# A change to a kernel

A Trainium2 kernel in raw Bass. Each change is traced through the code before it is run; then its result is given, and at the end why.

## The inputs

From the reference program:

~~~python
kernel_name = 'mk_gnn_resnorm_d2_gnn_r32_b40e53'
~~~

The reference program's inputs, by name, type and shape:

~~~text
x: float32 [1250, 512]
src: int32 [20000]
dst: int32 [20000]
edge_attr_32: float32 [20000, 32]
edge_attr_4: float32 [20000, 4]
L0_gnn_W: float32 [512, 512]
L0_gnn_b: float32 [512]
L0_gnn_a: float32 [1024, 1]
L1_gnn_W_pre0: float32 [128, 128]
L1_gnn_b_pre0: float32 [128]
L1_gnn_W_pre1: float32 [128, 128]
L1_gnn_W_nd0: float32 [128, 128]
L1_gnn_b_nd0: float32 [128]
L1_gnn_W_nd1: float32 [128, 128]
L1_gnn_W_g1: float32 [256, 256]
L1_gnn_b_g1: float32 [256]
L1_gnn_W_g2: float32 [256, 256]
L1_gnn_b_g2: float32 [256]
L1_gnn_W_f1: float32 [32, 32]
L1_gnn_W_f2: float32 [32, 512]
L1_gnn_W_s1: float32 [384, 32]
L1_gnn_W_s2: float32 [32, 512]
L1_gnn_W_o0: float32 [128, 128]
L1_gnn_b_o0: float32 [128]
L1_gnn_W_o1: float32 [128, 128]
~~~

## The kernel

This version passes the check below. Parts that the changes do not touch are left out, as marked.

~~~python
import numpy as np
import concourse.bass as bass
from concourse import mybir
from contextlib import ExitStack
F32 = mybir.dt.float32
F32R = mybir.dt.float32r
I32 = mybir.dt.int32
BF16 = mybir.dt.bfloat16
ALU = mybir.AluOpType
ACT = mybir.ActivationFunctionType
AX = mybir.AxisListType
N, D, E = 1250, 512, 20000
MUL, HID, EA, SH = 128, 32, 32, 4
P = 128
NB = -(-N // P)
NPAD = NB * P
LASTN = N - (NB - 1) * P
EP = 125
EC = E // EP
GE = 2 * P
NG = (E + NB * (GE - 1)) // GE
NT = 2 * NG
assert NG % 4 == 0
ROW = EA + SH + 2
IL, JD = EA + SH, EA + SH + 1
XT = D + 2
TC, ONE = D, D + 1
TW = D + 3 * MUL
R = 4
SLOPE = 0.1
EPS = 1e-5
NS = 4
def build(nc, x, src, dst, edge_rows, W, b, a, W_pre0, b_pre0, W_pre1, W_nd0, b_nd0, W_nd1, W_g1, b_g1,
          W_g2, b_g2, W_f1, W_f2, W_s1, W_s2, W_o0, b_o0, W_o1, out):
    ctx = ExitStack()
    with ctx:
        def sb(name, shape, dt=F32, scope=ctx):
            return scope.enter_context(nc.sbuf_tensor(name, shape, dt))
        def sem(name):
            return ctx.enter_context(nc.semaphore(name))
        slots_d = nc.dram_tensor("slots_d", [P * NT, ROW], F32, kind="Internal").ap()
        xt_d = nc.dram_tensor("xt_d", [NPAD, XT], F32, kind="Internal").ap()
        tab_d = nc.dram_tensor("tab_d", [NPAD, TW], F32, kind="Internal").ap()
        ident = sb("ident", [P, P])
# ... lines 45 to 47 left out
        iota = sb("iota", [P, P])
# ... lines 49 to 74 left out
        ring = sb("ring", [P, R * 2 * TW])
        er = ring[0:EP, 0:EC * ROW].rearrange("p (c w) -> p c w", w=ROW)
        xg = ring[:, 0:R * 2 * XT].rearrange("p (r k w) -> p r k w", r=R, k=2)
        xj = ring[:, :].rearrange("p (r k w) -> p r k w", r=R, k=2)
        ed = sb("ed", [P, R, 2, ROW])
# ... lines 80 to 119 left out
        ps = ctx.enter_context(nc.psum_tensor("ps", [P, 8, 512], F32))
# ... lines 121 to 137 left out
        vn = [0]
        def link(eng, ins):
            vn[0] += 1
            ins.then_inc(vc, 1)
            eng.wait_ge(vc, vn[0])
        with nc.Block() as block:
            loads = [0]
            @block.sync
            def _(sp):
                sp.dma_start(si[:, 0, :], src.rearrange("(p c) -> p c", p=EP)).then_inc(in_e, 16)
                sp.dma_start(si[:, 1, :], dst.rearrange("(p c) -> p c", p=EP)).then_inc(in_e, 16)
                sp.wait_ge(consts, 1)
                sp.dma_start(xt[:, 0:NB - 1, 0:D], x[0:(NB - 1) * P, :].rearrange("(b p) n -> p b n", p=P)).then_inc(in_x, 16)
                sp.dma_start(xt[0:LASTN, NB - 1, 0:D], x[(NB - 1) * P:N, :]).then_inc(in_x, 16)
                sp.dma_start(er, edge_rows.rearrange("(p c) w -> p c w", p=EP)).then_inc(in_er, 16)
                sp.wait_ge(fill_ready, 1)
                sd = slots_d.rearrange("(p t) w -> p t w", p=P)
                for c in range(NT // 22):
                    sp.dma_start(sd[:, 22 * c:22 * c + 22, :], fill[:, :, :]).then_inc(filled, 16)
                sp.wait_ge(filled, 16 * (NT // 22))
                sp.wait_ge(xt_ready, 1)
                sp.dma_start(xt_d.rearrange("(b p) n -> p b n", p=P), xt[:, :, :]).then_inc(xt_out, 16)
                sp.wait_ge(xt_out, 16)
            @block.scalar
            def _(act):
                def load(dst_, src_):
                    loads[0] += 1
                    act.dma_start(dst_, src_).then_inc(in_w, 16)
                load(W_sb[:, :, :], W.rearrange("(c p) n -> p c n", p=P))
                load(a_bc[:, :, :].rearrange("p c n -> p (c n)"), a.rearrange("n o -> (o n)").partition_broadcast(P))
                load(b_bc[:, :], b.partition_broadcast(P))
                load(bnd_bc[:, :], b_nd0.partition_broadcast(P))
                load(bo_bc[:, :], b_o0.partition_broadcast(P))
                load(bpre[:, :], b_pre0.rearrange("(p o) -> p o", o=1))
                for c in range(2):
                    load(bg1[:, c:c + 1], b_g1[P * c:P * c + P].rearrange("(p o) -> p o", o=1))
                    load(bg2[:, c:c + 1], b_g2[P * c:P * c + P].rearrange("(p o) -> p o", o=1))
                for d_, s_ in ((wpre0, W_pre0), (wpre1, W_pre1), (wnd0, W_nd0), (wnd1, W_nd1), (wo0, W_o0), (wo1, W_o1), (wf1, W_f1)):
                    load(d_[:, :], s_)
                load(wg1[:, :, :], W_g1.rearrange("(c p) n -> p c n", p=P))
                load(wg2[:, :, :], W_g2.rearrange("(c p) n -> p c n", p=P))
                load(ws1[:, :, :], W_s1.rearrange("(c p) n -> p c n", p=P))
                for q in range(4):
                    load(wfull[32 * q:32 * q + 32, 0, :], W_s2)
                    load(wfull[32 * q:32 * q + 32, 1, :], W_f2)
                act.wait_ge(in_w, 16 * loads[0])
                act.wait_ge(wabc_ready, 1)
                act.activation(wa_bc[:, :, :], ps[:, 0:2, :], ACT.Copy).then_inc(wabc_ready, 1)
                act.wait_ge(sbc_ready, 1)
                act.activation(s_bc[:, :, :].rearrange("p b n -> p (b n)"),
                               ps[:, 2:5, :].rearrange("p b n -> p (b n)")[:, 0:NB * P], ACT.Copy).then_inc(sbc_ready, 1)
            NLOADS = 28
            @block.gpsimd
            def _(g):
                g.memset(xt[:, NB - 1, :], 0.0).then_inc(consts, 1)
                g.iota(iota_i[:, :], [[1, P]], base=0, channel_multiplier=0).then_inc(pool_c, 1)
                g.memset(ident[:, :], 0.0).then_inc(pool_c, 1)
                g.memset(ones[:, :], 1.0).then_inc(pool_c, 1)
                g.memset(fill[:, :, :], 0.0).then_inc(pool_c, 1)
                g.wait_ge(pool_c, 4)
                g.tensor_copy(iota[:, :], iota_i[:, :]).then_inc(pool_c, 1)
                g.affine_select(out=ident[:, :], in_=ident[:, :], compare_op=ALU.not_equal, fill=1.0, base=0,
                                pattern=[[-1, P]], channel_multiplier=1).then_inc(pool_c, 1)
                g.affine_select(out=below[:, :], in_=ones[:, :], compare_op=ALU.is_gt, fill=0.0, base=0,
                                pattern=[[1, P]], channel_multiplier=-1).then_inc(pool_c, 1)
                g.memset(fill[:, :, IL], -1.0).then_inc(fill_ready, 1)
                g.memset(odd32[:, :], 0.0).then_inc(pool_c, 1)
                g.memset(upper[:, :], 0.0).then_inc(pool_c, 1)
                g.memset(half[:, :], 0.5).then_inc(pool_c, 1)
                g.memset(epsc[:, :], EPS).then_inc(pool_c, 1)
                g.memset(ones10[:, :], 1.0).then_inc(pool_c, 1)
                g.memset(acc[:, :, :], 0.0).then_inc(pool_c, 1)
                g.wait_ge(pool_c, 13)
                g.affine_select(out=acc[:, NB - 1, D:D + 1], in_=acc[:, NB - 1, D:D + 1], compare_op=ALU.is_gt, fill=1.0,
                                base=LASTN, pattern=[[0, 1]], channel_multiplier=-1).then_inc(pool_c, 1)
# ... lines 213 to 288 left out
            def _(pe):
                pe.wait_ge(pool_c, 14)
                pe.wait_ge(rowtot_ready, 1)
                pe.matmul(ps[:, 5, 0:NB], ones[0:EP, :], rowtot[:, :], start=True, stop=True)
                pe.matmul(ps[0:EP, 6, 0:NB], below[0:EP, 0:EP], rowtot[:, :], start=True, stop=True).then_inc(base_ready, 1)
                pe.wait_ge(wa_ready, 1)
                for h in range(2):
                    for c in range(4):
                        mm = pe.matmul(ps[:, h, P * c:P * c + P], wa[:, c, h:h + 1].to_broadcast([P, P]), ident[:, :],
                                       start=True, stop=True)
                mm.then_inc(wabc_ready, 1)
                pe.wait_ge(score_ready, 1)
                for q in range(NB):
                    mm = pe.matmul(ps[:, 2 + q // 4, P * (q % 4):P * (q % 4) + P],
                                   score[:, 0, q:q + 1].to_broadcast([P, P]), ident[:, :], start=True, stop=True)
                mm.then_inc(sbc_ready, 1)
# ... lines 305 to 308 left out
        with nc.Block() as block:
            @block.vector
            def _(v):
                def batch(c, h, guard):
                    if guard is not None:
                        v.wait_ge(scattered[h], guard)
                    v.tensor_scalar(stage[:, h, :, :].bitcast(I32), er[:, bass.ds(c, NS), :].bitcast(I32), 0, None, ALU.bitwise_or)
                    v.tensor_copy(stage_pos[:, h, :], rowpos[:, bass.ds(c, NS)]).then_inc(staged, 1)
                batch(0, 0, None)
                batch(NS, 1, None)
                with v.Fori(1, EC // (2 * NS)) as i:
                    for h in range(2):
                        batch(i * (2 * NS) + h * NS, h, i * (16 * NS))
            @block.gpsimd
            def _(g):
                with g.Fori(0, EC // (2 * NS)) as i:
                    for h in range(2):
                        g.wait_ge(staged, i * 2 + (h + 1))
                        g.sem_inc(issue, 1)
                        for k in range(NS):
                            g.indirect_dma_start(slots_d[:, :], bass.IndirectOffsetOnAxis(ap=stage_pos[:, h, k:k + 1], axis=0),
                                                 stage[:, h, k, :], None).then_inc(scattered[h], 16)
                for h in range(2):
                    g.wait_ge(scattered[h], 16 * NS * (EC // (2 * NS)))
# ... lines 333 to 349 left out
        acc_done = sem("acc_done")
        issue1 = sem("issue1")
        def pipelined(eng, *stages):
            for i in range(2 * R):
                for lag, step in stages:
                    if i >= lag:
                        step(i - lag, (i - lag) % R, (i - lag) // R + 1)
            with eng.Fori(0, (NG - 2 * R) // R) as j:
                for c in range(R):
                    for lag, step in stages:
                        g0 = 2 * R + c - lag
                        step(j * R + g0, g0 % R, j + (g0 // R + 1))
            for i in range(NG, NG + max(lag for lag, _ in stages)):
                for lag, step in stages:
                    if i - lag < NG:
                        step(i - lag, (i - lag) % R, (i - lag) // R + 1)
        def first(g, m):
            return isinstance(g, int) and g < m
        with nc.Block() as block:
            @block.sync
            def _(sp):
                def load(g, r, n):
                    if not first(g, R):
                        sp.wait_ge(a_done, g - (R - 1))
                    sp.dma_start(ed[:, r, :, :], sd2[:, bass.ds(g * 2, 2), :]).then_inc(ed_in[r], 16)
                pipelined(sp, (0, load))
            @block.gpsimd
            def _(gp):
                def gather(g, r, n):
                    if not first(g, R):
                        gp.wait_ge(row_done, g - (R - 1))
                        gp.sem_inc(issue1, 1)
                    gp.wait_ge(ed_in[r], n * 16)
                    gp.sem_inc(issue1, 1)
                    for k in range(2):
                        gp.indirect_dma_start(xg[:, r, k, :], None, xt_d[:, :],
                                              bass.IndirectOffsetOnAxis(ap=ed[:, r, k, JD:JD + 1].bitcast(I32), axis=0))\
                          .then_inc(xg_in[r], 16)
                pipelined(gp, (0, gather))
            @block.vector
            def _(v):
                def early(g, r, n):
                    blk_r = v.value_load(gblk[0:1, bass.ds(g, 1)], min_val=0, max_val=NB - 1)
                    v.wait_ge(ed_in[r], n * 16)
                    for k in range(2):
                        ins = v.scalar_tensor_tensor(junk2[:, k, :], iota[:, :], ed[:, r, k, IL:IL + 1],
                                                     s_bc[:, bass.ds(blk_r, 1), :].rearrange("p b n -> p (b n)"),
                                                     ALU.is_equal, ALU.mult, accum_out=sv[:, r, k:k + 1])
                    ins.then_inc(s_done, 1)
                    v.wait_ge(s_done, g + 1)
                    v.wait_ge(xg_in[r], n * 32)
                    v.tensor_tensor(z[:, r, :], sv[:, r, :], xg[:, r, :, TC], ALU.add).then_inc(z_done, 1)
                    v.wait_ge(z_done, g + 1)
                    v.scalar_tensor_tensor(zl[:, r, :], z[:, r, :], SLOPE, z[:, r, :], ALU.mult, ALU.max).then_inc(zl_done, 1)
                def late(g, r, n):
                    v.wait_ge(e_done, g + 1)
                    for k in range(2):
                        ins = v.tensor_scalar(aw[:, r, k, :], iota[:, :], ed[:, r, k, IL:IL + 1], ev[:, r, k:k + 1],
                                              ALU.is_equal, ALU.mult)
                    ins.then_inc(a_done, 1)
                def later(g, r, n):
                    blk_r = v.value_load(gblk[0:1, bass.ds(g, 1)], min_val=0, max_val=NB - 1)
                    v.wait_ge(row_done, g + 1)
                    u = r % 2
                    if not first(g, 1):
                        v.wait_ge(acc_done, g)
                    dst_ = acc[:, bass.ds(blk_r, 1), :].rearrange("p b n -> p (b n)")
                    v.tensor_tensor(dst_, dst_, ps[:, 2 * u:2 * u + 2, :].rearrange("p b n -> p (b n)")[:, 0:D + 1],
                                    ALU.add).then_inc(acc_done, 1)
                pipelined(v, (0, early), (1, late), (2, later))
            @block.scalar
            def _(act):
                def body(g, r, n):
                    act.wait_ge(zl_done, g + 1)
                    act.activation(ev[:, r, :], zl[:, r, :], ACT.Exp).then_inc(e_done, 1)
                pipelined(act, (0, body))
            @block.tensor
            def _(pe):
                def body(g, r, n):
                    u = r % 2
                    pe.wait_ge(a_done, g + 1)
                    if not first(g, 2):
                        pe.wait_ge(acc_done, g - 1)
                    for k in range(2):
                        pe.matmul(ps[:, 2 * u, :], aw[:, r, k, :], xg[:, r, k, 0:D], start=(k == 0), stop=(k == 1))
                        mm = pe.matmul(ps[:, 2 * u + 1, 0:1], aw[:, r, k, :], xg[:, r, k, ONE:ONE + 1],
                                       start=(k == 0), stop=(k == 1))
                    mm.then_inc(row_done, 1)
                pipelined(pe, (0, body))
# ... lines 439 to 464 left out
        VN, AN, PN = 20, 9, 8
        def pair_psum(k0, n):
            return ps[:, k0:k0 + n, :]
        with nc.Block() as block:
            @block.vector
            def _(v):
                link(v, v.tensor_tensor(xt[:, :, 0:D], xt[:, :, 0:D], b_bc[:, :].unsqueeze(1).to_broadcast([P, NB, D]), ALU.add))
                with v.Fori(0, NB // 2) as q:
                    vb = q * VN
                    step = [0]
                    def done(ins):
                        step[0] += 1
                        ins.then_inc(q_v, 1)
                    def own():
                        v.wait_ge(q_v, vb + step[0])
                    two = bass.ds(q * 2, 2)
                    done(v.tensor_scalar(rcp[:, :], acc[:, two, D], 1.0, None, ALU.mult))
# ... lines 482 to 610 left out
            def _(sp):
                with sp.Fori(0, NB // 2) as q:
                    sp.wait_ge(q_v, q * VN + 19)
                    sp.dma_start(tab_d[bass.ds(q * GE, GE), :].rearrange("(k p) w -> p k w", p=P), tabrow[:, :, :]).then_inc(tab_out, 16)
                sp.wait_ge(tab_out, 16 * (NB // 2))
            @block.gpsimd
            def _(gp):
                gp.wait_ge(tab_out, 16 * (NB // 2))
                gp.memset(acc[:, :, :], 0.0)
        nodes.close()
        sweep2 = ExitStack()
        oh = sb("oh", [P, R, 2, P], scope=sweep2)
        shr = sb("shr", [P, R, 2, SH], scope=sweep2)
        ohT = sb("ohT", [P, 2, GE], F32R, scope=sweep2)
        eaT = sb("eaT", [HID, 2, GE], scope=sweep2)
        P0c = sb("P0c", [P, 2, P], scope=sweep2)
        prod = sb("prod", [P, 2, 3 * MUL], scope=sweep2)
        ipT = sb("ipT", [P, GE], scope=sweep2)
        lx = sb("lx", [P, 512], scope=sweep2)
        sp_ = sb("sp_", [P, 512], scope=sweep2)
        sph = sb("sph", [P, 512], F32R, scope=sweep2)
        hcomb = sb("hcomb", [P, 2, 512], F32R, scope=sweep2)
        S_sb = sb("S_sb", [P, 2, D], scope=sweep2)
        wv = sb("wv", [P, 2, D], scope=sweep2)
        t1 = sb("t1", [P, 2, P], scope=sweep2)
        dd = sb("dd", [P, 3, 2, P], scope=sweep2)
        bb = sb("bb", [P, 2, P], scope=sweep2)
        cc = sb("cc", [P, 2, 3 * P], scope=sweep2)
        msg = W_sb[:, :, :].rearrange("p (u k) n -> p u k n", u=2)
        ed2 = [sem(f"ed2_{r}") for r in range(R)]
        xj_in = [sem(f"xj_in{r}") for r in range(R)]
        issue2 = sem("issue2")
        oh_ready = sem("oh_ready")
        tr_ready = sem("tr_ready")
# ... lines 645 to 660 left out
        f_ready = sem("f_ready")
        w_done = sem("w_done")
        c_done = sem("c_done")
        lv = sem("lv")
        msg_ready = sem("msg_ready")
        sum_ready = sem("sum_ready")
        acc2_done = sem("acc2_done")
        LV = 4
        psT, psH, psS, psF, psA = ps[:, 0, :], ps[:, 3, :], ps[:, 4, :], ps[:, 5:7, :], ps[:, 7, :]
        def after(eng, s_, count):
            if not (isinstance(count, int) and count <= 0):
                eng.wait_ge(s_, count)
        with nc.Block() as block:
            @block.sync
            def _(sp):
                def load(g, r, n):
                    if not first(g, R):
                        sp.wait_ge(prod_ready, g - (R - 1))
                    sp.dma_start(ed[:, r, :, :], sd2[:, bass.ds(g * 2, 2), :]).then_inc(ed2[r], 16)
                pipelined(sp, (0, load))
            @block.gpsimd
            def _(gp):
                def gather(g, r, n):
                    if not first(g, R):
                        gp.wait_ge(msg_ready, g - (R - 1))
                        gp.sem_inc(issue2, 1)
                    gp.wait_ge(ed2[r], n * 16)
                    gp.sem_inc(issue2, 1)
                    for k in range(2):
                        gp.indirect_dma_start(xj[:, r, k, :], None, tab_d[:, :],
                                              bass.IndirectOffsetOnAxis(ap=ed[:, r, k, JD:JD + 1].bitcast(I32), axis=0))\
                          .then_inc(xj_in[r], 16)
                def vectors(g, r, n):
                    gp.wait_ge(w_done, g + 1)
                    for k in range(2):
                        ins = gp.tensor_tensor(cc[:, k, :].rearrange("p (m n) -> p m n", m=3),
                                               xj[:, r, k, P:D].rearrange("p (m n) -> p m n", m=3),
                                               wv[:, k, P:2 * P].unsqueeze(1).to_broadcast([P, 3, P]), ALU.mult)
                    ins.then_inc(c_done, 1)
                pipelined(gp, (0, gather), (3, vectors))
            @block.tensor
            def _(pe):
                def turn_rows(g, r, n):
                    pe.wait_ge(oh_ready, g + 1)
                    after(pe, ipT_ready, g)
                    after(pe, eaT_ready, g)
                    for k in range(2):
                        pe.transpose(psT[:, P * k:P * k + P], oh[:, r, k, :], ident[:, :])
                    for k in range(2):
                        mm = pe.transpose(psT[0:EA, GE + P * k:GE + P * k + P], ed[:, r, k, 0:EA], ident[:, :])
                    mm.then_inc(tr_ready, 1)
                def sources(g, r, n):
                    u = r % 2
                    blk_r = pe.value_load(gblk[0:1, bass.ds(g, 1)], min_val=0, max_val=NB - 1)
                    pe.wait_ge(ohT_ready, g + 1)
                    after(pe, prod_ready, g)
                    for k in range(2):
                        for part, tab in enumerate((p1h, p1l)):
                            mm = pe.matmul(ps[:, 1 + k, 0:3 * MUL], ohT[:, u, P * k:P * k + P],
                                           tab[:, bass.ds(blk_r, 1), :].rearrange("p b n -> p (b n)"),
                                           start=(part == 0), stop=(part == 1))
                    mm.then_inc(pi_ready, 1)
                def inner(g, r, n):
                    pe.wait_ge(prod_ready, g + 1)
                    pe.wait_ge(eaT_ready, g + 1)
                    for k in range(2):
                        for c in range(3):
                            mm = pe.matmul(psT[:, P * k:P * k + P], prod[:, k, P * c:P * c + P], ident[:, :], is_transpose=True,
                                           start=(c == 0), stop=(c == 2))
                    mm.then_inc(ip_ready, 1)
                def hidden(g, r, n):
                    u = r % 2
                    pe.wait_ge(ipT_ready, g + 1)
                    pe.wait_ge(p0c_ready, g + 1)
                    after(pe, sp_done, g)
                    pe.matmul(psH[:, 0:GE], ws1c[:, :, :].rearrange("p q h -> p (q h)"), ipT[:, :], start=True, stop=False)
                    pe.matmul(psH[:, 0:GE], P0c[:, u, :], ohT[:, u, :].bitcast(F32), start=False, stop=True)
                    pe.matmul(psH[:, GE:512], wf1r[:, :, :].rearrange("p q h -> p (q h)"), eaT[:, u, :],
                              start=True, stop=True).then_inc(hid_ready, 1)
                def factors0(g, r, n):
                    u = r % 2
                    pe.wait_ge(comb_ready, g + 1)
                    after(pe, s_copied, g * 2)
                    pe.matmul(psS, hcomb[:, u, 0:P], wstack[:, 0, :], start=True, stop=True).then_inc(s_ready, 1)
                    after(pe, w_done, g)
                    for k in range(2):
                        mm = pe.matmul(psF[:, k, :], hcomb[:, u, GE + P * k:GE + P * k + P], wstack[:, 1, :], start=True, stop=True)
                    mm.then_inc(f_ready, 1)
                def factors1(g, r, n):
                    u = r % 2
                    pe.wait_ge(s_copied, g * 2 + 1)
                    pe.matmul(psS, hcomb[:, u, P:GE], wstack[:, 0, :], start=True, stop=True).then_inc(s_ready, 1)
                def sums(g, r, n):
                    u = r % 2
                    pe.wait_ge(msg_ready, g + 1)
                    after(pe, acc2_done, g)
                    for k in range(2):
                        mm = pe.matmul(psA, oh[:, r, k, :], msg[:, u, k, :], start=(k == 0), stop=(k == 1))
                    mm.then_inc(sum_ready, 1)
                pipelined(pe, (3, factors0), (1, inner), (3, factors1), (4, sums), (0, turn_rows), (1, hidden), (0, sources))
            @block.scalar
            def _(act):
                def factor_out(g, r, n):
                    for k in range(2):
                        act.wait_ge(s_ready, g * 2 + (k + 1))
                        if k == 0:
                            after(act, w_done, g)
                        act.activation(S_sb[:, k, 0:GE], psS[:, 0:GE], ACT.Copy, scale=shr[:, r, k, 0:1])
                        act.activation(S_sb[:, k, GE:512], psS[:, GE:512], ACT.Copy).then_inc(s_copied, 1)
                def inner_out(g, r, n):
                    act.wait_ge(ip_ready, g + 1)
                    after(act, hid_ready, g)
                    act.activation(ipT[:, :], psT[:, 0:GE], ACT.Copy).then_inc(ipT_ready, 1)
                def rows_out(g, r, n):
                    u = r % 2
                    act.wait_ge(tr_ready, g + 1)
                    after(act, hid_ready, g - 1)
                    act.activation(ohT[:, u, :], psT[:, 0:GE], ACT.Copy).then_inc(ohT_ready, 1)
                    act.activation(eaT[:, u, :], psT[0:EA, GE:512], ACT.Copy).then_inc(eaT_ready, 1)
                def node_part(g, r, n):
                    u = r % 2
                    blk_r = act.value_load(gblk[0:1, bass.ds(g, 1)], min_val=0, max_val=NB - 1)
                    act.activation(P0c[:, u, :], P0[:, bass.ds(blk_r, 1), :].rearrange("p b n -> p (b n)"), ACT.Copy).then_inc(p0c_ready, 1)
                def log_part(g, r, n):
                    act.wait_ge(hid_ready, g + 1)
                    after(act, sp_done, g)
                    act.activation(lx[:, :], psH, ACT.Abs).then_inc(abs_done, 1)
                    act.wait_ge(abs_done, g + 1)
                    act.activation(lx[:, :], lx[:, :], ACT.Exp, scale=-1.0).then_inc(exp_done, 1)
                    act.wait_ge(exp_done, g + 1)
                    act.activation(lx[:, :], lx[:, :], ACT.Ln, scale=0.5, bias=half[:, 0:1]).then_inc(ln_done, 1)
                def high_part(g, r, n):
                    act.wait_ge(sp_done, g + 1)
                    after(act, comb_ready, g)
                    act.activation(sph[:, :], sp_[:, :], ACT.Copy, scale=odd32[:, 0:1]).then_inc(sph_done, 1)
                act.preload_act_table_set("natural_log_exp_and_others")
                pipelined(act, (3, factor_out), (1, inner_out), (2, high_part), (0, node_part), (0, rows_out), (1, log_part))
            @block.vector
            def _(v):
                def sh(r, k, m):
                    return shr[:, r, k, m:m + 1]
                def one_hot(g, r, n):
                    v.wait_ge(ed2[r], n * 16)
                    after(v, sum_ready, g - (R - 1))
                    v.tensor_copy(shr[:, r, :, :], ed[:, r, :, EA:EA + SH])
                    for k in range(2):
                        ins = v.tensor_scalar(oh[:, r, k, :], iota[:, :], ed[:, r, k, IL:IL + 1], None, ALU.is_equal)
                    ins.then_inc(oh_ready, 1)
                def products(g, r, n):
                    v.wait_ge(xj_in[r], n * 32)
                    v.wait_ge(pi_ready, g + 1)
                    after(v, ip_ready, g)
                    v.tensor_tensor(prod[:, :, :], ps[:, 1:3, 0:3 * MUL], xj[:, r, :, D:TW], ALU.mult).then_inc(prod_ready, 1)
                def split(g, r, n):
                    u = r % 2
                    v.wait_ge(sph_done, g + 1)
                    after(v, f_ready, g - 1)
                    after(v, s_ready, g * 2 - 2)
                    v.tensor_tensor(hcomb[:, u, :], sp_[:, :], sph[:, :].bitcast(F32), ALU.subtract).then_inc(comb_ready, 1)
                def softplus(g, r, n):
                    v.wait_ge(ln_done, g + 1)
                    after(v, comb_ready, g)
                    v.scalar_tensor_tensor(sp_[:, :], psH, 0.0, lx[:, :], ALU.max, ALU.add).then_inc(sp_done, 1)
                def messages(g, r, n):
                    u = r % 2
                    v.wait_ge(f_ready, g + 1)
                    v.wait_ge(s_copied, g * 2 + 2)
                    after(v, c_done, g)
                    v.tensor_tensor(wv[:, :, :], S_sb[:, :, :], psF, ALU.mult).then_inc(w_done, 1)
                    after(v, sum_ready, g - 1)
                    after(v, msg_ready, g)
                    lb = g * LV
                    for k in range(2):
                        v.tensor_scalar(dd[:, 0, k, :], xj[:, r, k, P:2 * P], sh(r, k, 1), None, ALU.mult)
                    v.wait_ge(w_done, g + 1)
                    v.tensor_tensor(bb[:, :, :], wv[:, :, GE:3 * P], xj[:, r, :, 0:P], ALU.mult).then_inc(lv, 1)
                    v.tensor_tensor(t1[:, :, :], wv[:, :, 0:P], xj[:, r, :, 0:P], ALU.mult)
                    v.wait_ge(lv, lb + 1)
                    for k in range(2):
                        ins = v.scalar_tensor_tensor(dd[:, 1, k, :], xj[:, r, k, 2 * P:3 * P], sh(r, k, 2), dd[:, 0, k, :], ALU.mult, ALU.add)
                    ins.then_inc(lv, 1)
                    v.wait_ge(lv, lb + 2)
                    for k in range(2):
                        ins = v.scalar_tensor_tensor(dd[:, 2, k, :], xj[:, r, k, 3 * P:D], sh(r, k, 3), dd[:, 1, k, :], ALU.mult, ALU.add)
                    ins.then_inc(lv, 1)
                    v.wait_ge(lv, lb + 3)
                    v.scalar_tensor_tensor(dd[:, 0, :, :], dd[:, 2, :, :], 1.0 / 3.0 ** 0.5, wv[:, :, 3 * P:D], ALU.mult, ALU.mult).then_inc(lv, 1)
                    v.wait_ge(lv, lb + 4)
                    v.tensor_tensor(msg[:, u, :, 0:P], t1[:, :, :], dd[:, 0, :, :], ALU.add)
                    v.wait_ge(c_done, g + 1)
                    for m in range(3):
                        for k in range(2):
                            ins = v.scalar_tensor_tensor(msg[:, u, k, P * (m + 1):P * (m + 2)], bb[:, k, :], sh(r, k, m + 1),
                                                         cc[:, k, P * m:P * m + P], ALU.mult, ALU.add)
                    ins.then_inc(msg_ready, 1)
                def accumulate(g, r, n):
                    blk_r = v.value_load(gblk[0:1, bass.ds(g, 1)], min_val=0, max_val=NB - 1)
                    v.wait_ge(sum_ready, g + 1)
                    after(v, acc2_done, g)
                    dst_ = acc[:, bass.ds(blk_r, 1), 0:D].rearrange("p b n -> p (b n)")
                    v.tensor_tensor(dst_, dst_, psA, ALU.add).then_inc(acc2_done, 1)
                pipelined(v, (1, products), (0, one_hot), (2, split), (3, messages), (1, softplus), (4, accumulate))
        sweep2.close()
# ... lines 864 to 876 left out
        FV = 8
        with nc.Block() as block:
            @block.vector
            def _(v):
                with v.Fori(0, NB // 2) as q:
# ... lines 882 to 886 left out
                    def own():
                        v.wait_ge(f_v, fb + step[0])
                    two = bass.ds(q * 2, 2)
                    done(v.tensor_tensor(ya[:, :, :], acc[:, two, 0:D], selfx[:, two, :], ALU.add))
# ... lines 891 to 920 left out
            def _(act):
                with act.Fori(0, NB // 2) as q:
                    act.wait_ge(f_p, q * 2 + 1)
                    act.activation(yT[:, :, :], pair_psum(0, 2), ACT.Copy).then_inc(f_a, 1)
                    act.wait_ge(f_v, q * FV + 5)
                    act.activation(sd_[:, :], mv[:, :, 1], ACT.Sqrt, bias=epsc[:, 0:1]).then_inc(f_a, 1)
            @block.tensor
            def _(pe):
                with pe.Fori(0, NB // 2) as q:
                    pe.wait_ge(f_v, q * FV + 1)
                    for k in range(2):
                        for c in range(4):
                            mm = pe.transpose(ps[:, k, P * c:P * c + P], ya[:, k, P * c:P * c + P], ident[:, :])
                    mm.then_inc(f_p, 1)
                    pe.wait_ge(f_a, q * 2 + 1)
                    for k in range(2):
                        for c in range(4):
                            mm = pe.matmul(ps[:, 2 + k, P * c:P * c + P], yT[:, k, P * c:P * c + P],
                                           (wo1 if c else wo0)[:, :], start=True, stop=True)
                    mm.then_inc(f_p, 1)
            @block.sync
            def _(sp):
                with sp.Fori(0, NB // 2) as q:
                    sp.wait_ge(f_v, q * FV + 7)
                    sp.dma_start(out[bass.ds(q * GE, GE), :].rearrange("(k p) w -> p k w", p=P), x1c[:, :, :]).then_inc(out_done, 16)
                sp.wait_ge(out_done, 16 * (NB // 2))
def kernel(x, src, dst, edge_attr_32, edge_attr_4, L0_gnn_W, L0_gnn_b, L0_gnn_a, L1_gnn_W_pre0, L1_gnn_b_pre0,
# ... lines 948 to 960 left out
    args = [nc.dram_tensor(n, v.shape, mybir.dt.from_np(v.dtype), kind="ExternalInput").ap() for n, v in arrays.items()]
    o = nc.dram_tensor("out", [NPAD, D], F32, kind="ExternalOutput").ap()
# ... lines 963 to 966 left out
~~~

## The check

Each version is built for the chip and then run in the instruction-level simulator with its race detector on. The run must end, and the outputs must be finite and agree with the reference within bounds. A version can fail by a data race, a semaphore race, a deadlock, NaN or inf, wrong values, a read of memory that it has not written, or a refusal by the build. The simulator fills memory that was never written with NaN and refuses most reads of bytes that still belong to an earlier tile.

## Change 1, to the kernel above

~~~diff
--- before.py
+++ after.py
@@ -20,13 +20,14 @@
 GE = 2 * P
 NG = (E + NB * (GE - 1)) // GE
 NT = 2 * NG
-assert NG % 4 == 0
 ROW = EA + SH + 2
 IL, JD = EA + SH, EA + SH + 1
 XT = D + 2
 TC, ONE = D, D + 1
 TW = D + 3 * MUL
 R = 4
+U = 8
+assert NG % U == 0 and U % R == 0
 SLOPE = 0.1
 EPS = 1e-5
 NS = 4
@@ -350,32 +351,34 @@
         acc_done = sem("acc_done")
         issue1 = sem("issue1")
         def pipelined(eng, *stages):
-            for i in range(2 * R):
+            for i in range(U):
                 for lag, step in stages:
                     if i >= lag:
-                        step(i - lag, (i - lag) % R, (i - lag) // R + 1)
-            with eng.Fori(0, (NG - 2 * R) // R) as j:
-                for c in range(R):
+                        step(i - lag, i - lag, (i - lag) // R + 1)
+            with eng.Fori(0, (NG - U) // U) as j:
+                for i in range(U):
                     for lag, step in stages:
-                        g0 = 2 * R + c - lag
-                        step(j * R + g0, g0 % R, j + (g0 // R + 1))
+                        g0 = U + i - lag
+                        step(j * U + g0, g0 % U, j * (U // R) + (g0 // R + 1))
             for i in range(NG, NG + max(lag for lag, _ in stages)):
                 for lag, step in stages:
                     if i - lag < NG:
-                        step(i - lag, (i - lag) % R, (i - lag) // R + 1)
+                        step(i - lag, (i - lag) % U, (i - lag) // R + 1)
         def first(g, m):
             return isinstance(g, int) and g < m
         with nc.Block() as block:
             @block.sync
             def _(sp):
-                def load(g, r, n):
+                def load(g, c, n):
+                    r = c % R
                     if not first(g, R):
                         sp.wait_ge(a_done, g - (R - 1))
                     sp.dma_start(ed[:, r, :, :], sd2[:, bass.ds(g * 2, 2), :]).then_inc(ed_in[r], 16)
                 pipelined(sp, (0, load))
             @block.gpsimd
             def _(gp):
-                def gather(g, r, n):
+                def gather(g, c, n):
+                    r = c % R
                     if not first(g, R):
                         gp.wait_ge(row_done, g - (R - 1))
                         gp.sem_inc(issue1, 1)
@@ -388,7 +391,8 @@
                 pipelined(gp, (0, gather))
             @block.vector
             def _(v):
-                def early(g, r, n):
+                def early(g, c, n):
+                    r = c % R
                     blk_r = v.value_load(gblk[0:1, bass.ds(g, 1)], min_val=0, max_val=NB - 1)
                     v.wait_ge(ed_in[r], n * 16)
                     for k in range(2):
@@ -401,13 +405,15 @@
                     v.tensor_tensor(z[:, r, :], sv[:, r, :], xg[:, r, :, TC], ALU.add).then_inc(z_done, 1)
                     v.wait_ge(z_done, g + 1)
                     v.scalar_tensor_tensor(zl[:, r, :], z[:, r, :], SLOPE, z[:, r, :], ALU.mult, ALU.max).then_inc(zl_done, 1)
-                def late(g, r, n):
+                def late(g, c, n):
+                    r = c % R
                     v.wait_ge(e_done, g + 1)
                     for k in range(2):
                         ins = v.tensor_scalar(aw[:, r, k, :], iota[:, :], ed[:, r, k, IL:IL + 1], ev[:, r, k:k + 1],
                                               ALU.is_equal, ALU.mult)
                     ins.then_inc(a_done, 1)
-                def later(g, r, n):
+                def later(g, c, n):
+                    r = c % R
                     blk_r = v.value_load(gblk[0:1, bass.ds(g, 1)], min_val=0, max_val=NB - 1)
                     v.wait_ge(row_done, g + 1)
                     u = r % 2
@@ -419,13 +425,15 @@
                 pipelined(v, (0, early), (1, late), (2, later))
             @block.scalar
             def _(act):
-                def body(g, r, n):
+                def body(g, c, n):
+                    r = c % R
                     act.wait_ge(zl_done, g + 1)
                     act.activation(ev[:, r, :], zl[:, r, :], ACT.Exp).then_inc(e_done, 1)
                 pipelined(act, (0, body))
             @block.tensor
             def _(pe):
-                def body(g, r, n):
+                def body(g, c, n):
+                    r = c % R
                     u = r % 2
                     pe.wait_ge(a_done, g + 1)
                     if not first(g, 2):
@@ -619,7 +627,7 @@
                 gp.memset(acc[:, :, :], 0.0)
         nodes.close()
         sweep2 = ExitStack()
-        oh = sb("oh", [P, R, 2, P], scope=sweep2)
+        oh = sb("oh", [P, U, 2, P], scope=sweep2)
         shr = sb("shr", [P, R, 2, SH], scope=sweep2)
         ohT = sb("ohT", [P, 2, GE], F32R, scope=sweep2)
         eaT = sb("eaT", [HID, 2, GE], scope=sweep2)
@@ -634,8 +642,8 @@
         wv = sb("wv", [P, 2, D], scope=sweep2)
         t1 = sb("t1", [P, 2, P], scope=sweep2)
         dd = sb("dd", [P, 3, 2, P], scope=sweep2)
-        bb = sb("bb", [P, 2, P], scope=sweep2)
-        cc = sb("cc", [P, 2, 3 * P], scope=sweep2)
+        bb = sb("bb", [P, 2, 2, P], scope=sweep2)
+        oh_sh = sb("oh_sh", [P, 2, 2, 3, P], scope=sweep2)
         msg = W_sb[:, :, :].rearrange("p (u k) n -> p u k n", u=2)
         ed2 = [sem(f"ed2_{r}") for r in range(R)]
         xj_in = [sem(f"xj_in{r}") for r in range(R)]
@@ -661,6 +669,7 @@
         f_ready = sem("f_ready")
         w_done = sem("w_done")
         c_done = sem("c_done")
+        oh_sh_ready = sem("oh_sh_ready")
         lv = sem("lv")
         msg_ready = sem("msg_ready")
         sum_ready = sem("sum_ready")
@@ -673,14 +682,16 @@
         with nc.Block() as block:
             @block.sync
             def _(sp):
-                def load(g, r, n):
+                def load(g, c, n):
+                    r = c % R
                     if not first(g, R):
                         sp.wait_ge(prod_ready, g - (R - 1))
                     sp.dma_start(ed[:, r, :, :], sd2[:, bass.ds(g * 2, 2), :]).then_inc(ed2[r], 16)
                 pipelined(sp, (0, load))
             @block.gpsimd
             def _(gp):
-                def gather(g, r, n):
+                def gather(g, c, n):
+                    r = c % R
                     if not first(g, R):
                         gp.wait_ge(msg_ready, g - (R - 1))
                         gp.sem_inc(issue2, 1)
@@ -690,26 +701,31 @@
                         gp.indirect_dma_start(xj[:, r, k, :], None, tab_d[:, :],
                                               bass.IndirectOffsetOnAxis(ap=ed[:, r, k, JD:JD + 1].bitcast(I32), axis=0))\
                           .then_inc(xj_in[r], 16)
-                def vectors(g, r, n):
+                def vectors(g, c, n):
+                    r = c % R
+                    u = c % 2
+                    after(gp, sum_ready, g - 1)
                     gp.wait_ge(w_done, g + 1)
                     for k in range(2):
-                        ins = gp.tensor_tensor(cc[:, k, :].rearrange("p (m n) -> p m n", m=3),
+                        ins = gp.tensor_tensor(msg[:, u, k, P:D].rearrange("p (m n) -> p m n", m=3),
                                                xj[:, r, k, P:D].rearrange("p (m n) -> p m n", m=3),
                                                wv[:, k, P:2 * P].unsqueeze(1).to_broadcast([P, 3, P]), ALU.mult)
                     ins.then_inc(c_done, 1)
                 pipelined(gp, (0, gather), (3, vectors))
             @block.tensor
             def _(pe):
-                def turn_rows(g, r, n):
+                def turn_rows(g, c, n):
+                    r = c % R
                     pe.wait_ge(oh_ready, g + 1)
                     after(pe, ipT_ready, g)
                     after(pe, eaT_ready, g)
                     for k in range(2):
-                        pe.transpose(psT[:, P * k:P * k + P], oh[:, r, k, :], ident[:, :])
+                        pe.transpose(psT[:, P * k:P * k + P], oh[:, c, k, :], ident[:, :])
                     for k in range(2):
                         mm = pe.transpose(psT[0:EA, GE + P * k:GE + P * k + P], ed[:, r, k, 0:EA], ident[:, :])
                     mm.then_inc(tr_ready, 1)
-                def sources(g, r, n):
+                def sources(g, c, n):
+                    r = c % R
                     u = r % 2
                     blk_r = pe.value_load(gblk[0:1, bass.ds(g, 1)], min_val=0, max_val=NB - 1)
                     pe.wait_ge(ohT_ready, g + 1)
@@ -720,15 +736,17 @@
                                            tab[:, bass.ds(blk_r, 1), :].rearrange("p b n -> p (b n)"),
                                            start=(part == 0), stop=(part == 1))
                     mm.then_inc(pi_ready, 1)
-                def inner(g, r, n):
+                def inner(g, c, n):
+                    r = c % R
                     pe.wait_ge(prod_ready, g + 1)
                     pe.wait_ge(eaT_ready, g + 1)
                     for k in range(2):
-                        for c in range(3):
-                            mm = pe.matmul(psT[:, P * k:P * k + P], prod[:, k, P * c:P * c + P], ident[:, :], is_transpose=True,
-                                           start=(c == 0), stop=(c == 2))
+                        for m in range(3):
+                            mm = pe.matmul(psT[:, P * k:P * k + P], prod[:, k, P * m:P * m + P], ident[:, :], is_transpose=True,
+                                           start=(m == 0), stop=(m == 2))
                     mm.then_inc(ip_ready, 1)
-                def hidden(g, r, n):
+                def hidden(g, c, n):
+                    r = c % R
                     u = r % 2
                     pe.wait_ge(ipT_ready, g + 1)
                     pe.wait_ge(p0c_ready, g + 1)
@@ -737,7 +755,8 @@
                     pe.matmul(psH[:, 0:GE], P0c[:, u, :], ohT[:, u, :].bitcast(F32), start=False, stop=True)
                     pe.matmul(psH[:, GE:512], wf1r[:, :, :].rearrange("p q h -> p (q h)"), eaT[:, u, :],
                               start=True, stop=True).then_inc(hid_ready, 1)
-                def factors0(g, r, n):
+                def factors0(g, c, n):
+                    r = c % R
                     u = r % 2
                     pe.wait_ge(comb_ready, g + 1)
                     after(pe, s_copied, g * 2)
@@ -746,42 +765,61 @@
                     for k in range(2):
                         mm = pe.matmul(psF[:, k, :], hcomb[:, u, GE + P * k:GE + P * k + P], wstack[:, 1, :], start=True, stop=True)
                     mm.then_inc(f_ready, 1)
-                def factors1(g, r, n):
+                def factors1(g, c, n):
+                    r = c % R
                     u = r % 2
                     pe.wait_ge(s_copied, g * 2 + 1)
                     pe.matmul(psS, hcomb[:, u, P:GE], wstack[:, 0, :], start=True, stop=True).then_inc(s_ready, 1)
-                def sums(g, r, n):
+                def sums(g, c, n):
+                    r = c % R
                     u = r % 2
                     pe.wait_ge(msg_ready, g + 1)
+                    pe.wait_ge(c_done, g + 1)
+                    pe.wait_ge(oh_sh_ready, g + 1)
                     after(pe, acc2_done, g)
                     for k in range(2):
-                        mm = pe.matmul(psA, oh[:, r, k, :], msg[:, u, k, :], start=(k == 0), stop=(k == 1))
+                        pe.matmul(psA, oh[:, c, k, :], msg[:, u, k, :], start=(k == 0), stop=False)
+                        for m in range(3):
+                            mm = pe.matmul(psA[:, P * (m + 1):P * (m + 2)], oh_sh[:, u, k, m, :], bb[:, u, k, :],
+                                           start=False, stop=(k == 1))
                     mm.then_inc(sum_ready, 1)
                 pipelined(pe, (3, factors0), (1, inner), (3, factors1), (4, sums), (0, turn_rows), (1, hidden), (0, sources))
             @block.scalar
             def _(act):
-                def factor_out(g, r, n):
+                def factor_out(g, c, n):
+                    r = c % R
                     for k in range(2):
                         act.wait_ge(s_ready, g * 2 + (k + 1))
                         if k == 0:
                             after(act, w_done, g)
                         act.activation(S_sb[:, k, 0:GE], psS[:, 0:GE], ACT.Copy, scale=shr[:, r, k, 0:1])
                         act.activation(S_sb[:, k, GE:512], psS[:, GE:512], ACT.Copy).then_inc(s_copied, 1)
-                def inner_out(g, r, n):
+                def scaled_rows(g, c, n):
+                    r, u = c % R, c % 2
+                    after(act, sum_ready, g - 1)
+                    for k in range(2):
+                        for m in range(3):
+                            ins = act.activation(oh_sh[:, u, k, m, :], oh[:, c, k, :], ACT.Copy, scale=shr[:, r, k, m + 1:m + 2])
+                    ins.then_inc(oh_sh_ready, 1)
+                def inner_out(g, c, n):
+                    r = c % R
                     act.wait_ge(ip_ready, g + 1)
                     after(act, hid_ready, g)
                     act.activation(ipT[:, :], psT[:, 0:GE], ACT.Copy).then_inc(ipT_ready, 1)
-                def rows_out(g, r, n):
+                def rows_out(g, c, n):
+                    r = c % R
                     u = r % 2
                     act.wait_ge(tr_ready, g + 1)
                     after(act, hid_ready, g - 1)
                     act.activation(ohT[:, u, :], psT[:, 0:GE], ACT.Copy).then_inc(ohT_ready, 1)
                     act.activation(eaT[:, u, :], psT[0:EA, GE:512], ACT.Copy).then_inc(eaT_ready, 1)
-                def node_part(g, r, n):
+                def node_part(g, c, n):
+                    r = c % R
                     u = r % 2
                     blk_r = act.value_load(gblk[0:1, bass.ds(g, 1)], min_val=0, max_val=NB - 1)
                     act.activation(P0c[:, u, :], P0[:, bass.ds(blk_r, 1), :].rearrange("p b n -> p (b n)"), ACT.Copy).then_inc(p0c_ready, 1)
-                def log_part(g, r, n):
+                def log_part(g, c, n):
+                    r = c % R
                     act.wait_ge(hid_ready, g + 1)
                     after(act, sp_done, g)
                     act.activation(lx[:, :], psH, ACT.Abs).then_inc(abs_done, 1)
@@ -789,39 +827,45 @@
                     act.activation(lx[:, :], lx[:, :], ACT.Exp, scale=-1.0).then_inc(exp_done, 1)
                     act.wait_ge(exp_done, g + 1)
                     act.activation(lx[:, :], lx[:, :], ACT.Ln, scale=0.5, bias=half[:, 0:1]).then_inc(ln_done, 1)
-                def high_part(g, r, n):
+                def high_part(g, c, n):
+                    r = c % R
                     act.wait_ge(sp_done, g + 1)
                     after(act, comb_ready, g)
                     act.activation(sph[:, :], sp_[:, :], ACT.Copy, scale=odd32[:, 0:1]).then_inc(sph_done, 1)
                 act.preload_act_table_set("natural_log_exp_and_others")
-                pipelined(act, (3, factor_out), (1, inner_out), (2, high_part), (0, node_part), (0, rows_out), (1, log_part))
+                pipelined(act, (3, factor_out), (1, inner_out), (2, high_part), (0, node_part), (0, rows_out), (1, log_part), (3, scaled_rows))
             @block.vector
             def _(v):
                 def sh(r, k, m):
                     return shr[:, r, k, m:m + 1]
-                def one_hot(g, r, n):
+                def one_hot(g, c, n):
+                    r = c % R
                     v.wait_ge(ed2[r], n * 16)
-                    after(v, sum_ready, g - (R - 1))
+                    after(v, sum_ready, g - (U - 1))
                     v.tensor_copy(shr[:, r, :, :], ed[:, r, :, EA:EA + SH])
                     for k in range(2):
-                        ins = v.tensor_scalar(oh[:, r, k, :], iota[:, :], ed[:, r, k, IL:IL + 1], None, ALU.is_equal)
+                        ins = v.tensor_scalar(oh[:, c, k, :], iota[:, :], ed[:, r, k, IL:IL + 1], None, ALU.is_equal)
                     ins.then_inc(oh_ready, 1)
-                def products(g, r, n):
+                def products(g, c, n):
+                    r = c % R
                     v.wait_ge(xj_in[r], n * 32)
                     v.wait_ge(pi_ready, g + 1)
                     after(v, ip_ready, g)
                     v.tensor_tensor(prod[:, :, :], ps[:, 1:3, 0:3 * MUL], xj[:, r, :, D:TW], ALU.mult).then_inc(prod_ready, 1)
-                def split(g, r, n):
+                def split(g, c, n):
+                    r = c % R
                     u = r % 2
                     v.wait_ge(sph_done, g + 1)
                     after(v, f_ready, g - 1)
                     after(v, s_ready, g * 2 - 2)
                     v.tensor_tensor(hcomb[:, u, :], sp_[:, :], sph[:, :].bitcast(F32), ALU.subtract).then_inc(comb_ready, 1)
-                def softplus(g, r, n):
+                def softplus(g, c, n):
+                    r = c % R
                     v.wait_ge(ln_done, g + 1)
                     after(v, comb_ready, g)
                     v.scalar_tensor_tensor(sp_[:, :], psH, 0.0, lx[:, :], ALU.max, ALU.add).then_inc(sp_done, 1)
-                def messages(g, r, n):
+                def messages(g, c, n):
+                    r = c % R
                     u = r % 2
                     v.wait_ge(f_ready, g + 1)
                     v.wait_ge(s_copied, g * 2 + 2)
@@ -833,7 +877,7 @@
                     for k in range(2):
                         v.tensor_scalar(dd[:, 0, k, :], xj[:, r, k, P:2 * P], sh(r, k, 1), None, ALU.mult)
                     v.wait_ge(w_done, g + 1)
-                    v.tensor_tensor(bb[:, :, :], wv[:, :, GE:3 * P], xj[:, r, :, 0:P], ALU.mult).then_inc(lv, 1)
+                    v.tensor_tensor(bb[:, u, :, :], wv[:, :, GE:3 * P], xj[:, r, :, 0:P], ALU.mult).then_inc(lv, 1)
                     v.tensor_tensor(t1[:, :, :], wv[:, :, 0:P], xj[:, r, :, 0:P], ALU.mult)
                     v.wait_ge(lv, lb + 1)
                     for k in range(2):
@@ -846,14 +890,9 @@
                     v.wait_ge(lv, lb + 3)
                     v.scalar_tensor_tensor(dd[:, 0, :, :], dd[:, 2, :, :], 1.0 / 3.0 ** 0.5, wv[:, :, 3 * P:D], ALU.mult, ALU.mult).then_inc(lv, 1)
                     v.wait_ge(lv, lb + 4)
-                    v.tensor_tensor(msg[:, u, :, 0:P], t1[:, :, :], dd[:, 0, :, :], ALU.add)
-                    v.wait_ge(c_done, g + 1)
-                    for m in range(3):
-                        for k in range(2):
-                            ins = v.scalar_tensor_tensor(msg[:, u, k, P * (m + 1):P * (m + 2)], bb[:, k, :], sh(r, k, m + 1),
-                                                         cc[:, k, P * m:P * m + P], ALU.mult, ALU.add)
-                    ins.then_inc(msg_ready, 1)
-                def accumulate(g, r, n):
+                    v.tensor_tensor(msg[:, u, :, 0:P], t1[:, :, :], dd[:, 0, :, :], ALU.add).then_inc(msg_ready, 1)
+                def accumulate(g, c, n):
+                    r = c % R
                     blk_r = v.value_load(gblk[0:1, bass.ds(g, 1)], min_val=0, max_val=NB - 1)
                     v.wait_ge(sum_ready, g + 1)
                     after(v, acc2_done, g)
~~~

### Trace

1. Hunks in order.
- Constants: `U = 8`, assertion on `NG % U` and `U % R`.
- `pipelined`: unroll of U; the second step argument becomes c = g mod 8.
- Sweep 1 steps: `r = c % R` throughout.
- `oh` goes from R to U slots; `bb` gains a dimension of 2; `cc` is gone; `oh_sh` [P,2,2,3,P] and semaphore `oh_sh_ready` are new.
- `vectors` (gpsimd) writes `msg[:, u, k, P:D]` and waits on `sum_ready`.
- PE: `turn_rows` reads `oh[:, c]`; `inner` renames its loop variable; `sums` gets two waits and six more matmuls into `psA` (bank 7).
- Scalar: new `scaled_rows` at lag 3, last in the list.
- Vector: `one_hot` waits `sum_ready` for g-(U-1) instead of g-(R-1); `messages` loses `wait_ge(c_done, g + 1)` and its last six instructions; `msg_ready` moves to the first-quarter add.

2. Loop arithmetic. NG = (20000 + 10*255)//256 = 22550//256 = 88, and 88 % 8 = 0. The prologue covers i = 0..7. `Fori(0, 10)` covers i = 8..87. With j=0, i=0, lag=4, g0 = 4, c = 4, n = 2, equal to 4//4+1. With j=9, i=7, lag=0: g = 72+15 = 87, c = 7, n = 18+3+1 = 22 = 87//4+1. The epilogue with i=88, lag=4 gives g=84, c=4, n=22. All counts agree, and r = c % 4 = g % 4 in each part. In the prologue c = i - lag is at most 7, inside `oh`.

3. Sweep 1 keeps its slots and semaphore values, since r and n are unchanged. `first(g, m)` is false inside the loop, where g is at least 6 for lag 2, so no needed wait is lost.

4. Space per partition. `oh` grows 4096 bytes, `bb` 1024, `oh_sh` adds 6144, `cc` gives back 3072: net 8192. Many allocations are in left-out lines, so the total cannot be formed.

5. `sums`. The k=0 matmul with start=True covers all 512 columns of bank 7 and sets the bits there. The three `oh_sh` matmuls add to columns 128..511 with start=False, and k=1 adds again. The Trainium skill's PSUM page says a matmul without the first flag adds where the bit is set, so the sums are right. Algebra: sum over rows of oh*sh*bb equals the former bb*sh term, and `msg` P:D carries the former `cc` term. Operands are F32 in SBUF, K=128, output 128 columns: legal.

6. `bb[:, u]` write at g against PE reads by sums(g-2): `after(v, sum_ready, g - 1)` stands before it and closes it. `bb` for PE: the later `msg_ready` increment follows `lv` waits that cover it. `msg[:, u, k, P:D]` write on gpsimd against sums(g-2): `after(gp, sum_ready, g - 1)` closes it; the read by sums(g) is covered by `c_done, g + 1`. `wv` rewrite against `vectors`: `after(v, c_done, g)` remains. `oh_sh[:, u]` rewrite: `after(act, sum_ready, g - 1)` closes it.

7. Does `scaled_rows(g)` read `oh` and `shr` after they are written? It has no wait of its own on `oh_ready`, but scalar ran `rows_out(g)` three iterations earlier with `tr_ready >= g+1`, and PE had `oh_ready >= g+1` before that. The write side is ordered.

8. Is `oh[:, c]` safe against reuse? `one_hot(g)` waits sums(g-8), which waited `oh_sh_ready` for g-8, so both readers of the slot have finished.

9. Is `shr[:, r]` safe as well? It still has R = 4 slots, yet `one_hot(g)` now waits only `sum_ready >= g-7`. Readers of slot r for group g-4 are `factor_out`, `messages` and the new `scaled_rows`. `messages(g-4)` is earlier on Vector and waited `s_copied >= 2(g-4)+2`, so `factor_out(g-4)` is finished. For `scaled_rows(g-4)` take g = 8: `one_hot(8)` writes `shr[:, 0]` and waits `sum_ready >= 1`. `scaled_rows(4)` reads `shr[:, 0, k, m+1]` in scalar iteration 7, as the last entry after `log_part(6)`.

10. What does Vector hold before `one_hot(8)`? In iteration 7: `messages(4)` needs `s_copied` 10, from `factor_out(4)`, the first scalar step of iteration 7. `softplus(6)` needs `ln_done` 7, from `log_part(6)`, ahead of `scaled_rows(4)`. `accumulate(3)` needs `sum_ready` 4; sums(3) waits `oh_sh_ready >= 4`, which is `scaled_rows(3)`. In iteration 8 `products(7)` needs `pi_ready` 8: `sources(7)` needs `ohT_ready` 8, from `rows_out(7)`, also ahead of `scaled_rows(4)`. `ed2[0]` comes from load(8), which waits `prod_ready >= 5`. `xj_in[3]` for group 7 comes from gather(7), waiting `msg_ready >= 4`. None of these needs `oh_sh_ready >= 5`. So `v.tensor_copy(shr[:, r, :, :], ...)` for group 8 is unordered with six activations reading the same slot as scale. The old wait g-(R-1) = 5 would have reached sums(4), and with it this reader.

11. The first occurrence is g = 4: `after(v, sum_ready, -3)` emits nothing, and `one_hot(4)` writes slot 0 that `scaled_rows(0)` reads in scalar iteration 3. The same chain holds one ring earlier.

12. `gather(g)` overwrites `xj[:, r]`, read by `vectors(g-4)`. It waits `msg_ready >= g-3`, which used to imply `c_done >= g-3`. `messages(g-4)` now waits only `c_done >= g-4`. Program order on gpsimd remains, but the GPSIMD page of the Trainium skill warns that consecutive Pool instructions are no barrier between its cores, and the DMA engines move the data. This is a second possible unordered pair, first at g = 4.

13. Deadlock: `scaled_rows(g)` in scalar iteration g+3 needs sums(g-2) from PE iteration g+2, which needs messages(g-2), vectors(g-2) and scaled_rows(g-2), all from iteration g+1. No cycle appears.

14. Weighing: arithmetic, slots of `oh`, PSUM accumulation and progress hold. The `shr` slot is rewritten with no wait that reaches its new Scalar reader, and the `xj` refill lost its tie to `c_done`. A detector that follows ordering should report a data race, before any value comparison. Remaining doubt lies in how strictly the detector judges and in the unprinted space total.

Verdict before the run: it fails with a data race (chance of passing: 10 in 100).

### Result

The version failed with a data race.

~~~text
RaceCondition: Single-core race (core 0)
WRITE(ring) without proper synchronization with prior op READ(ring) which is Pool instruction #367, but this WRITE is only synchronized with Pool instructions through #358. The current op is SDMA packets on SWDGE queue 0 (qPoolDynamic) engines 0,1,2,3,4,5,6,7,8,9,10,11,12,13,14,15 (#344 on engine 0).
Prior Instruction I-2234 :  PL TensorTensor wait:S[w_done]>=1 out=[dt.float32@W_sb_set+128:[[2048, 128], [1, 384]]] in=[dt.float32@ring_set+128:[[7168, 128], [1, 384]], dt.float32@wv_set+128:[[1024, 128], [0, 3], [1, 128]]] op=AluOpType.mult 
Current Instruction I-2242 :  PL DMACopy out=[dt.float32@ring_set:[[7168, 128], [1, 896]]] in=[dt.float32@tab_d_set:[[896, 1280], [1, 896]], dt.int32@ed_set+37:[[304, 128], [1, 1]], R[Pool_last_index_2240]] queue=qPoolDynamic mode=Copy oob_is_err=True cce_op=AluOpType.bypass single_packet=False ant_dge_precooked=False  update:S[xj_in0]+=16
~~~

## Trying a fix

Step 12 found it: write I-2242 on `ring` is `gather(4)`, read I-2234 (Pool #367) is `vectors(0)`, `k=0`; synchronization ends at #358. `gather` needs `c_done` at `g-3`. Steps 9 to 11 name the same slip on `shr`: `one_hot` needs `oh_sh_ready` at `g-3`.

~~~diff
--- before.py
+++ after.py
@@ -695,4 +695,5 @@
                     if not first(g, R):
                         gp.wait_ge(msg_ready, g - (R - 1))
+                        gp.wait_ge(c_done, g - (R - 1))
                         gp.sem_inc(issue2, 1)
                     gp.wait_ge(ed2[r], n * 16)
@@ -843,4 +844,5 @@
                     v.wait_ge(ed2[r], n * 16)
                     after(v, sum_ready, g - (U - 1))
+                    after(v, oh_sh_ready, g - (R - 1))
                     v.tensor_copy(shr[:, r, :, :], ed[:, r, :, EA:EA + SH])
                     for k in range(2):
~~~

Each refill now waits for its four-groups-older reader: `vectors(g-4)` for `xj`, `scaled_rows(g-4)` for `shr`. Both run one iteration earlier on their engines, so no cycle forms, and the eight `oh` slots stay. Further increments of both semaphores follow the counted ones. No space is added. A remaining risk is `sums`, where columns 0 to 127 of `psA` never get `stop=True`; a strict simulator could object, though the flag does not alter the sum. Chance of passing: 82 in 100.

The patched version stopped with an error in the simulator.

~~~text
RuntimeError: I-2657: start=False matmul into ps outside an open accumulation group in that PSUM bank (none started, already stopped, or the data belongs to another group): missing start=True?
~~~

### A second try, on top of the first

The `ring` race is no longer reported; the run now stops on a fault which that race hid. The message names I-2657, a matmul into `ps` with `start=False` and no open group in its bank. Only `sums` fits: at `k=1` the matmul for `m=0` carries `stop=(k == 1)` and closes the group in `psA`, bank 7, and `m=1` and `m=2` then follow with `start=False`. Change 1 set this off by putting one stop on each of three quarters, while columns 0 to 127 never get a stop. The repair here uses one opening and one closing matmul. Running the full-width `msg` matmul for `k=1` last closes all 512 columns. `hidden` opens and stops each group once.

~~~diff
--- before.py
+++ after.py
@@ -779,9 +779,10 @@
                     pe.wait_ge(oh_sh_ready, g + 1)
                     after(pe, acc2_done, g)
-                    for k in range(2):
-                        pe.matmul(psA, oh[:, c, k, :], msg[:, u, k, :], start=(k == 0), stop=False)
+                    pe.matmul(psA, oh[:, c, 0, :], msg[:, u, 0, :], start=True, stop=False)
+                    for k in range(2):
                         for m in range(3):
-                            mm = pe.matmul(psA[:, P * (m + 1):P * (m + 2)], oh_sh[:, u, k, m, :], bb[:, u, k, :],
-                                           start=False, stop=(k == 1))
+                            pe.matmul(psA[:, P * (m + 1):P * (m + 2)], oh_sh[:, u, k, m, :], bb[:, u, k, :],
+                                      start=False, stop=False)
+                    mm = pe.matmul(psA, oh[:, c, 1, :], msg[:, u, 1, :], start=False, stop=True)
                     mm.then_inc(sum_ready, 1)
                 pipelined(pe, (3, factors0), (1, inner), (3, factors1), (4, sums), (0, turn_rows), (1, hidden), (0, sources))
~~~

The first matmul opens the whole bank, six partial ones add inside it, and the last one covers all 512 columns and closes it. The same eight products are summed, only in another order, so values move by rounding at most. `sum_ready` stays on the last matmul and follows all reads of `msg`, `oh` and `bb`. What remains is a race later in sweep 2 that the earlier stops hid, which the trace of the waits does not show. Chance of passing: 88 in 100.

The patched version passed the check.

The run confirms both repairs together; the patched version was not run on a chip. The `c_done` wait cures the `xj` race with no surplus order. The `shr` wait orders a pair that no run reported or tested alone. It holds `one_hot` back only to `scaled_rows(g-4)`, a lead that was never safe to take, and the eight `oh` slots stay. The new order in `sums` meets the simulator's group rule, while the arithmetic stays the same but for rounding. That second patch therefore only satisfies the check; a fault that a chip could meet is cured by the waits of the first.

## Why change 1 failed

The first message demands that a DMA write issued from Pool be synchronized with a Pool read of the same bytes. By the Trainium skill's GPSIMD page, completion gates what waits on the semaphore and does not hold back the next Pool instruction.

Before the change, `messages` passed `v.wait_ge(c_done, g + 1)` before it incremented `msg_ready`, which protected the unchanged gather lines. The remaining `after(v, c_done, g)` reaches only `vectors(g-1)` and emits nothing at g = 0.

Whether a chip has the same hazard was not run.

The second fault has its own rule, which the second message gives: in the simulator the `start=False` matmuls of `sums` need a group still open in their bank. The old `sums` had one full-width start and one full-width stop. On a chip the stop has no effect: the Trainium skill's PSUM page gives `last_mm` the same behaviour as no flag, so the sums would have come out right there.

The trace in hindsight. The outcome was predicted rightly, but with another pair in front than the reported one: steps 9 to 11 and 14 led with `shr`, while the message names `ring`. Step 12 holds the true cause, yet calls it "a second possible unordered pair".

The `shr` chain recounts correctly, and no printed wait orders `scaled_rows(0)` before `one_hot(4)`. It is likely a second race, which no message reports.

Step 8 is false in "both readers of the slot": three steps read `oh[:, c]`, namely `turn_rows`, `scaled_rows` and `sums`. Its conclusion stands.

Step 5 is right about the sums but did not follow the stop flags through `k=1`, where `m=0` closes the group before two more matmuls. Step 14 then counted "PSUM accumulation" among what holds, and the second run refused it.

Step 4 rested on left-out allocations; the result shows that the build got through.

To carry over. When a consumer's wait is deleted or its increment moved earlier, list every other wait that relied on that increment to imply the deleted one, slot refills by a DMA from the same Pool queue included. When matmuls are added to an accumulation group, follow its start and stop flags in issue order: the simulator can refuse a `start=False` matmul in a bank whose group an earlier matmul has already closed.
